# Start-up reordering: the value projection split per batch across two PSUM banks, with its DRAM round trip, and the query-weight centring moved ahead of the key projection

A Trainium2 kernel in raw Bass, reviewed for correctness before it was run.

## The reference

~~~python
import numpy as np
import jax
import jax.numpy as jnp
def _softmax(x, axis=-1):
    return jax.nn.softmax(x, axis=axis)
def _gelu(x):
    return jax.nn.gelu(x, approximate=True)
def _silu(x):
    return jax.nn.silu(x)
def _sigmoid(x):
    return jax.nn.sigmoid(x)
def _layernorm(x, axis=-1, eps=1e-05):
    m = jnp.mean(x, axis=axis, keepdims=True)
    v = jnp.var(x, axis=axis, keepdims=True)
    return (x - m) / jnp.sqrt(v + eps)
def _scatter_add(tgt, idx, src, axis=0):
    return tgt.at[idx].add(src)
def _segment_sum(src, seg, n):
    return jax.ops.segment_sum(src, seg, n)
kernel_name = 'mk_xattn_ffn_d1_seqx_r4_cc687d'
def setup_inputs(seed: int=0):
    np.random.seed(seed)
    _w = jnp.asarray
    def _rec_inputs():
        import jax
        import jax.numpy as jnp
        _rk = jax.random.key(seed)
        x = -0.0002928 + 1 * jax.random.normal(jax.random.fold_in(_rk, 1), (2, 1024, 256), jnp.float32)
        _lenS = 1024 - jax.random.randint(jax.random.fold_in(_rk, 7), (2,), 0, max(1, 1024 // 4) + 1, jnp.int32)
        _lenS2 = 77 - jax.random.randint(jax.random.fold_in(_rk, 8), (2,), 0, max(1, 77 // 4) + 1, jnp.int32)
        _ctx_1024P = jax.random.normal(jax.random.fold_in(_rk, 11), (2, 16, 256), jnp.float32)
        _ctx_1024c = jax.random.dirichlet(jax.random.fold_in(_rk, 511), 0.3 * jnp.ones((16,), jnp.float32), (2, 77))
        _ctx_1024t = jnp.einsum('bsk,bkd->bsd', _ctx_1024c, _ctx_1024P)
        _ctx_1024t = _ctx_1024t * jax.lax.rsqrt(jnp.mean(jnp.square(_ctx_1024t)) + 1e-12) * 0.953939
        ctx_1024 = 2.81802e-05 + 1.00001 * (_ctx_1024t + 0.3 * jax.random.normal(jax.random.fold_in(_rk, 611), (2, 77, 256), jnp.float32))
        return (x, ctx_1024)
    x, ctx_1024 = _rec_inputs()
    def _L0_xattn_setup():
        import jax, jax.numpy as jnp
        import numpy as np
        D_MODEL = 256
        N_HEADS = 16
        HEAD_DIM = D_MODEL // N_HEADS
        key = jax.random.key(seed)
        k1, k2, k3, k4, k5, k6 = jax.random.split(key, 6)
        B, T_q, T_kv = (4, 256, 1024)
        s = 1.0 / np.sqrt(D_MODEL)
        return {'query': jax.random.normal(k1, (B, T_q, D_MODEL), dtype=jnp.float32), 'kv_source': jax.random.normal(k2, (B, T_kv, D_MODEL), dtype=jnp.float32), 'w_q': jax.random.normal(k3, (D_MODEL, D_MODEL), dtype=jnp.float32) * s, 'w_k': jax.random.normal(k4, (D_MODEL, D_MODEL), dtype=jnp.float32) * s, 'w_v': jax.random.normal(k5, (D_MODEL, D_MODEL), dtype=jnp.float32) * s, 'w_o': jax.random.normal(k6, (D_MODEL, D_MODEL), dtype=jnp.float32) * s}
    _L0_xattn_all = _L0_xattn_setup()
    _L0_xattn_in = {k: v for k, v in _L0_xattn_all.items() if k in ('w_q', 'w_k', 'w_v', 'w_o')}
    del _L0_xattn_all
    def _L0_ffn_setup():
        import jax, jax.numpy as jnp
        import numpy as np
        NUM_EXPERTS = 8
        TOP_K = 2
        ROUTE_SCALE = 1.0
        DIM = 256
        HID = 256
        B, S = (2, 1024)
        key = jax.random.key(seed)
        ks = jax.random.split(key, 9)
        sc = 0.05
        return {'x': jax.random.normal(ks[0], (B, S, DIM), dtype=jnp.float32), 'gate_w': jax.random.normal(ks[1], (NUM_EXPERTS, DIM), dtype=jnp.float32) * sc, 'w1': jax.random.normal(ks[2], (NUM_EXPERTS, HID, DIM), dtype=jnp.float32) * sc, 'w2': jax.random.normal(ks[3], (NUM_EXPERTS, DIM, HID), dtype=jnp.float32) * sc, 'w3': jax.random.normal(ks[4], (NUM_EXPERTS, HID, DIM), dtype=jnp.float32) * sc, 'sw1': jax.random.normal(ks[5], (HID, DIM), dtype=jnp.float32) * sc, 'sw2': jax.random.normal(ks[6], (DIM, HID), dtype=jnp.float32) * sc, 'sw3': jax.random.normal(ks[7], (HID, DIM), dtype=jnp.float32) * sc, 'expert_bias': jnp.zeros((NUM_EXPERTS,), dtype=jnp.float32)}
    _L0_ffn_all = _L0_ffn_setup()
    _L0_ffn_in = {k: v for k, v in _L0_ffn_all.items() if k in ('gate_w', 'w1', 'w2', 'w3', 'sw1', 'sw2', 'sw3', 'expert_bias')}
    del _L0_ffn_all
    return {'x': x, 'ctx_1024': ctx_1024, 'L0_xattn_w_q': _L0_xattn_in['w_q'], 'L0_xattn_w_k': _L0_xattn_in['w_k'], 'L0_xattn_w_v': _L0_xattn_in['w_v'], 'L0_xattn_w_o': _L0_xattn_in['w_o'], 'L0_ffn_gate_w': _L0_ffn_in['gate_w'], 'L0_ffn_w1': _L0_ffn_in['w1'], 'L0_ffn_w2': _L0_ffn_in['w2'], 'L0_ffn_w3': _L0_ffn_in['w3'], 'L0_ffn_sw1': _L0_ffn_in['sw1'], 'L0_ffn_sw2': _L0_ffn_in['sw2'], 'L0_ffn_sw3': _L0_ffn_in['sw3'], 'L0_ffn_expert_bias': _L0_ffn_in['expert_bias']}
def reference(x, ctx_1024, L0_xattn_w_q, L0_xattn_w_k, L0_xattn_w_v, L0_xattn_w_o, L0_ffn_gate_w, L0_ffn_w1, L0_ffn_w2, L0_ffn_w3, L0_ffn_sw1, L0_ffn_sw2, L0_ffn_sw3, L0_ffn_expert_bias):
    import jax
    import jax.numpy as jnp
    def _L0_xattn_ref(query, kv_source, w_q, w_k, w_v, w_o):
        import jax, jax.numpy as jnp
        import numpy as np
        D_MODEL = 256
        N_HEADS = 16
        HEAD_DIM = D_MODEL // N_HEADS
        B, T_q, _ = query.shape
        T_kv = kv_source.shape[1]
        q = (query @ w_q.T).reshape(B, T_q, N_HEADS, HEAD_DIM)
        k = (kv_source @ w_k.T).reshape(B, T_kv, N_HEADS, HEAD_DIM)
        v = (kv_source @ w_v.T).reshape(B, T_kv, N_HEADS, HEAD_DIM)
        scale = HEAD_DIM ** (-0.5)
        attn = jax.nn.softmax(jnp.einsum('bqhd,bkhd->bhqk', q, k) * scale, axis=-1)
        out = jnp.einsum('bhqk,bkhd->bqhd', attn, v).reshape(B, T_q, D_MODEL)
        return out @ w_o.T
    def _L0_ffn_ref(x, gate_w, w1, w2, w3, sw1, sw2, sw3, expert_bias):
        import jax, jax.numpy as jnp
        import numpy as np
        NUM_EXPERTS = 8
        TOP_K = 2
        ROUTE_SCALE = 1.0
        DIM = 256
        HID = 256
        B, S = (2, 1024)
        bs, slen, dim = x.shape
        xf = x.reshape(-1, dim)
        scores = jax.nn.sigmoid((xf @ gate_w.T).astype(jnp.float32))
        _, sel = jax.lax.top_k(scores + expert_bias[None, :], TOP_K)
        top_scores = jnp.take_along_axis(scores, sel, axis=1) * ROUTE_SCALE
        flat_sel = sel.reshape(-1)
        order = jnp.argsort(flat_sel, stable=True)
        scores_sorted = top_scores.reshape(-1)[order]
        tok_idx = order // TOP_K
        expert_ids = flat_sel[order]
        routed = xf[tok_idx]
        routed = (routed.astype(jnp.float32) * scores_sorted[:, None]).astype(x.dtype)
        out_r = jnp.zeros_like(routed)
        for e in range(NUM_EXPERTS):
            m = (expert_ids == e)[:, None]
            h = jax.nn.silu(routed @ w1[e].T) * (routed @ w3[e].T)
            out_r = out_r + jnp.where(m, h @ w2[e].T, jnp.zeros((), routed.dtype))
        shared = jax.nn.silu(xf @ sw1.T) * (xf @ sw3.T) @ sw2.T
        out_r = (out_r.astype(jnp.float32) * scores_sorted[:, None]).astype(x.dtype)
        out = shared.at[tok_idx].add(out_r)
        return out.reshape(bs, slen, dim)
    x = x + _L0_xattn_ref(_layernorm(x, axis=-1), ctx_1024, L0_xattn_w_q, L0_xattn_w_k, L0_xattn_w_v, L0_xattn_w_o)
    x = x + _L0_ffn_ref(_layernorm(x, axis=-1), L0_ffn_gate_w, L0_ffn_w1, L0_ffn_w2, L0_ffn_w3, L0_ffn_sw1, L0_ffn_sw2, L0_ffn_sw3, L0_ffn_expert_bias)
    return x
_drawn_inputs = setup_inputs
def setup_inputs(seed=0):
    import zlib
    import numpy as np
    out = dict(_drawn_inputs(seed))
    spreads = {'L0_ffn_expert_bias': (0.0, 0.1)}
    factors = {}
    for name, (base, spread) in spreads.items():
        noise = np.random.default_rng([zlib.crc32(name.encode()), seed]).standard_normal(out[name].shape)
        drawn = base * np.exp(spread * noise) if base else spread * noise
        out[name] = jnp.asarray(drawn.astype(out[name].dtype))
    for name, factor in factors.items():
        out[name] = (out[name] * factor).astype(out[name].dtype)
    return out
~~~

## The kernel before

This version passed the check below.

Parts that the change does not touch are left out, as marked.

~~~python
import numpy as np
import concourse.bass as bass
from concourse import mybir
F32 = mybir.dt.float32
F32R = mybir.dt.float32r
BF16 = mybir.dt.bfloat16
I32 = mybir.dt.int32
U32 = mybir.dt.uint32
ALU = mybir.AluOpType
ACT = mybir.ActivationFunctionType
AXX = mybir.AxisListType.X
P = 128
BATCH, SEQ, DIM = 2, 1024, 256
KEYS, HEADS = 77, 16
HD = DIM // HEADS
TOKENS = BATCH * SEQ
TILES = TOKENS // P
TILES_PER_BATCH = SEQ // P
KT = DIM // P
EXPERTS, TOPK = 8, 2
EPS = 1e-5
BANK = 512
HEADS_PER_BANK = 4
BANK_COLS = HEADS_PER_BANK * KEYS
HALF_COLS = HEADS * KEYS // 2
CHUNKS = -(-HEADS * KEYS // P)
WHOLE_CHUNKS, CHUNK_REST = divmod(HEADS * KEYS, P)
PCOLS = CHUNKS * P
VHEADS = 3
VN = CHUNKS * VHEADS
VW = VHEADS * HD
HV = HD + 1
VALUE_SPLIT = 8
SPLIT_FROM, SPLIT_PARTS = 2, (3, 3, 3, 3, 3, 3, 3, 2, 2, 2)
SCATTERS = {10: (0,), 11: (1,), 12: (2, 3), 14: (4, 5), 15: (6, 7)}
SHARED_SPLIT = {12: (0, 1), 14: (2, 3)}
SPLIT_BESIDE = {2: 6, 3: 7, 4: 8, 13: 9, 17: 10, 21: 11, 25: 12, 48: 13, 49: 14, 50: 15}
HOME = (2, 3, 0, 1, 4, 5, 2, 3, 4, 5, 2, 3, 4, 5, 2, 3)
UP = 2 * DIM
EW = KT * UP + KT * DIM
REGION = TOKENS + P
EXPERT, SCORE, ID_EVEN, ID_ODD = DIM, DIM + 2, DIM + 4, DIM + 5
ROW = DIM + 6
ROW_BUFS = 8
LIST_BUFS = 4
RESULTS = TOPK * TOKENS
TILES_B = TOPK * TOKENS // P + EXPERTS - 1
PART = 512
PARTS = (EXPERTS + 1) * EW // PART
PART_ORDER = tuple(range(EXPERTS * EW // PART, PARTS)) + tuple(range(EXPERTS * EW // PART))
SHARED_PARTS = EW // PART
STAGES = 4
PIECE = 256
GROUPS = ((0, 4), (4, 4), (8, 2), (10, 2), (12, 2), (14, 2))
PROJECTED = (8, 12, 14, 15, 16, 16)
EARLY = 9
ITEMS = TILES + TILES_B
LAST_EXPERT = EARLY + TILES_B - 1
POOL_SUMS = 4
SUM_GROUPS = ((0, 2), (2, 2), (4, 2), (6, 2), (8, 1), (9, 2), (11, 2), (13, 2), (15, 1))
LOGIT_COL, COUNT_COL = DIM, DIM + 32
RANK_COL, PEAK_COL = DIM, DIM
TABLE_LINKS = 13
WARM_UP = 7
TURNED_BANK = (0, 2, 3)
# ... lines 66 to 72 left out
CHOICE, MASKS, PLACES = 4, 5, 6
# ... lines 74 to 97 left out
def layer_kernel(nc, x, xt, ctxt, wqt, wkt, wvt, wot, gatet, bias, wffn, out):
    def sb(name, n, dt=F32):
        return nc.alloc_sbuf_tensor(name, [P, n], dt)
    lists = nc.dram_tensor("lists", [EXPERTS * REGION + P, ROW], F32, kind="Internal").ap()
    results = nc.dram_tensor("results", [RESULTS + 2 * P, DIM], F32, kind="Internal").ap()
    resid = sb("resid", TILES * DIM)
    value_rows = nc.dram_tensor("value_rows", [BATCH, HEADS * KEYS, HD], F32, kind="Internal").ap()
# ... lines 105 to 168 left out
    h_hi, h_lo = sb("h_hi", DIM, F32R), sb("h_lo", DIM, F32R)
    v_raw = hid[0:KEYS, 0:BATCH * DIM]
    v_rows = v_rows0[:, :], act_s[:, 0:CHUNKS * HD]
    is_mine, shares = sb("is_mine", TOPK), sb("shares", TOPK)
    share, place = sb("share", TILES_B), sb("place", TILES_B, I32)
    list_rows = probs[:, 0:LIST_BUFS * ROW]
    y_rows = probs_t[:, 0:2 * DIM]
    passed = probs_t[:, 2 * DIM:2 * DIM + TILES_B * EXPERTS]
    passed_n = probs_t[:, 2 * DIM + TILES_B * EXPERTS:2 * DIM + 2 * TILES_B * EXPERTS]
    sum_tiles = w_hi[:, 0:TILES * TOPK * DIM].bitcast(F32).rearrange("p (t w) -> p t w", t=TILES)
    psum = nc.alloc_psum_tensor("psum", [P, 8 * BANK], F32)
    bank = [psum[:, n * BANK:(n + 1) * BANK] for n in range(8)]
    o_b, q_b, a_b, r_b = bank[4:8]
    hidden_b, ht_b, y_b = (bank[1], bank[0]), bank[3], bank[2]
    score_view = (psum[:, 0:4 * BANK].rearrange("p (g c) -> p g c", g=4)[:, :, 0:BANK_COLS]
                  .rearrange("p g (h k) -> p g h k", k=KEYS))
    s = {name: nc.alloc_semaphore(name) for name in (
        "x0_in x1_in x2_in x3_in xt0_in xt1_in xt2_in xt3_in ctx_in wk_in wq_in wv_in wo_in gate_in bias_in "
        "w_in0 w_in1 w_in2 w_in3 split_hi split_lo "
        "filled masked pads_done k_ps k_high k_low k_masked head_rows v_ps v_out v_stored v_in0 v_in1 v_done "
        "mean_ps centred "
        "ln1_step rstd1_done q_ps q_high q_low s_ps maxed peak_ps peak_out shifted exped pt_ps pt_out "
        "pv_ps inv_done normed at_ps at_out o_ps x1_done ln2_step rstd2_done xn2_done "
        "t2_ps t2_out gate_ps tanh_g route_step rank_ps rank_read place_step dest_done "
        "scat0 scat1 scat2 scat3 scat4 scat5 scat6 scat7 counts_ps counted table_step pad_out "
        "x2_high x2_low b_in0 b_in1 b_in2 b_in3 b_t_ps b_x_high b_x_low b_h_ps b_silu b_hid b_ht_ps b_h_high b_h_low b_y_ps "
        "b_added b_y b_mine b_share b_meta b_out0 b_out1 "
        "c_in0 c_in1 c_in2 c_in3 c_in4 c_in5 c_in6 c_in7 c_in8 c_pool c_first c_sum c_out").split()}
    w_in, scat = [s[f"w_in{n}"] for n in range(STAGES)], [s[f"scat{n}"] for n in range(ROW_BUFS)]
    b_in, b_out = [s[f"b_in{n}"] for n in range(LIST_BUFS)], [s["b_out0"], s["b_out1"]]
    c_in = [s[f"c_in{n}"] for n in range(len(SUM_GROUPS))]
    links_of = [2 + 2 * n + 6 for _, n in GROUPS]
    links_before = [sum(links_of[:g]) for g in range(len(GROUPS))]
    with nc.Block() as block:
        @block.sync
        def _(sp):
            x_tiles = x.rearrange("(t p) d -> p t d", p=P)
            resid_tiles = resid[:, :].rearrange("p (t d) -> p t d", d=DIM)
            xt_tiles, turned = xt.rearrange("p (t d) -> p t d", d=DIM), v3(x_t[:, :], TILES)
            sp.dma_start(wk, wkt).then_inc(s["wk_in"], 16)
            sp.dma_start(turned[:, 0:1, :], xt_tiles[:, 0:1, :]).then_inc(s["xt0_in"], 16)
            sp.dma_start(resid_tiles[:, 0:1, :], x_tiles[:, 0:1, :]).then_inc(s["x0_in"], 16)
            sp.dma_start(turned[:, 1:3, :], xt_tiles[:, 1:3, :]).then_inc(s["xt1_in"], 16)
            sp.dma_start(resid_tiles[:, 1:3, :], x_tiles[:, 1:3, :]).then_inc(s["x1_in"], 16)
            sp.wait_ge(s["v_stored"], 16)
            sp.wait_ge(s["filled"], 17)
            for b in range(BATCH):
                to = v3(v_rows[b], CHUNKS)
                sp.dma_start(to[:, 0:WHOLE_CHUNKS, :], value_rows[b, 0:WHOLE_CHUNKS * P, :]
                             .rearrange("(c p) d -> p c d", p=P)).then_inc(s[f"v_in{b}"], 16)
                sp.dma_start(to[0:CHUNK_REST, WHOLE_CHUNKS, :],
                             value_rows[b, WHOLE_CHUNKS * P:, :]).then_inc(s[f"v_in{b}"], 16)
            sp.dma_start(turned[:, 3:9, :], xt_tiles[:, 3:9, :]).then_inc(s["xt2_in"], 16)
            sp.dma_start(wo[:, :], wot).then_inc(s["wo_in"], 16)
            sp.dma_start(resid_tiles[:, 3:9, :], x_tiles[:, 3:9, :]).then_inc(s["x2_in"], 16)
            for n, part in enumerate(PART_ORDER):
                if n == STAGES:
                    sp.dma_start(turned[:, 9:, :], xt_tiles[:, 9:, :]).then_inc(s["xt3_in"], 16)
                    sp.dma_start(resid_tiles[:, 9:, :], x_tiles[:, 9:, :]).then_inc(s["x3_in"], 16)
                need(sp, s["split_lo"], (n - STAGES + 1) * (PART // PIECE))
                sp.dma_start(w_stage[:, cols(n % STAGES, PART)],
                             wffn[:, cols(part, PART)]).then_inc(w_in[n % STAGES], 16)
            sp.wait_ge(s["pads_done"], 4)
            sp.dma_start(lists[EXPERTS * REGION:, :], pad_rows[:, :]).then_inc(s["pad_out"], 16)
            sp.wait_ge(s["counted"], 1)
            for e in range(EXPERTS):
                n_rows = sp.value_load(counts_i[0:1, e:e + 1])
                sp.dma_start(lists[bass.ds(n_rows + e * REGION, P), :], pad_rows[:, :]).then_inc(s["pad_out"], 16)
# ... lines 237 to 258 left out
        def _(pool):
            fills = ((ident, 0.0), (head_of, 1.0), (mean_of, 1.0 / DIM), (val_mask, 1.0), (upper, 1.0), (ones, 1.0),
                     (silu_table, 0.0), (ones_e, 1.0), (minus_half, -0.5), (row_max, 0.0), (v_rows0, 0.0), (act_s, 0.0))
            for t, value in fills:
                pool.memset(t[:, :], value).then_inc(s["filled"], 1)
            pool.memset(probs[:, HEADS * KEYS:PCOLS], 0.0).then_inc(s["filled"], 1)
            for t, pitch, n in ((iota_e, 1, EXPERTS), (iota_m, P, TILES), (iota_j, 1, TILES_B)):
                pool.iota(t[:, :], pattern=[[pitch, n]], base=0, channel_multiplier=0,
                          allow_small_or_imprecise_dtypes=True).then_inc(s["filled"], 1)
            pool.iota(ids[:, :], pattern=[[P * TOPK, TILES]], base=0, channel_multiplier=TOPK,
                      allow_small_or_imprecise_dtypes=True).then_inc(s["filled"], 1)
            pool.wait_ge(s["filled"], 17)
            def cut(t, op, fill, base, pattern, per_partition):
                pool.affine_select(out=t, in_=t, compare_op=op, fill=fill, base=base, pattern=[pattern],
                                   channel_multiplier=per_partition).then_inc(s["masked"], 1)
            cut(ident[:, :], ALU.not_equal, 1.0, 0, [-1, P], 1)
            cut(head_of[:, :], ALU.is_ge, 0.0, 0, [-HD, 2 * HEADS_PER_BANK], 1)
            pool.wait_ge(s["masked"], 2)
            cut(head_of[:, :], ALU.is_ge, 0.0, HD - 1, [HD, 2 * HEADS_PER_BANK], -1)
            pool.wait_ge(s["masked"], 3)
            pool.tensor_tensor(head_mask[:, :], head_of[:, 0:HEADS_PER_BANK], head_of[:, HEADS_PER_BANK:],
                               ALU.add).then_inc(s["masked"], 1)
            for c in range(CHUNKS):
                cut(val_mask[:, cols(c, VHEADS)], ALU.is_ge, 0.0, P * c - KEYS * head_base(c),
                    [-KEYS, VHEADS], 1)
            pool.wait_ge(s["masked"], 4 + CHUNKS)
            for c in range(CHUNKS):
                cut(val_mask[:, cols(c, VHEADS)], ALU.is_ge, 0.0, KEYS * head_base(c) + KEYS - 1 - P * c,
                    [KEYS, VHEADS], -1)
            cut(upper[:, :], ALU.is_ge, 0.0, -1, [1, P], -1)
            for a, b, value in ((0, ROW, 0.0), (EXPERT, EXPERT + TOPK, -1.0)):
                need(pool, s["pads_done"], 1 if a else 0)
                pool.memset(pad_rows[:, a:b], value).then_inc(s["pads_done"], 1)
            for a, extra in ((ID_EVEN, 0), (ID_ODD, P)):
                pool.iota(pad_rows[:, a:a + 1], pattern=[[0, 1]], base=RESULTS + extra, channel_multiplier=1,
                          allow_small_or_imprecise_dtypes=True).then_inc(s["pads_done"], 1)
            def query_scale(t):
                pool.wait_ge(s["ln1_step"], 3 * (t + 1))
# ... lines 297 to 313 left out
            def low_part(n):
                pool.wait_ge(s["split_hi"], n + 1)
                for piece in range(PART // PIECE):
                    to = bass.ds(PART_ORDER[n] * PART + piece * PIECE, PIECE)
                    of = bass.ds((n % STAGES) * PART + piece * PIECE, PIECE)
                    pool.tensor_tensor(w_lo[:, to], w_stage[:, of], w_hi[:, to].bitcast(F32),
                                       ALU.subtract).then_inc(s["split_lo"], 1)
            query_scale(0)
            for i in range(TILES):
# ... lines 323 to 346 left out
                pool.indirect_dma_start(
                    results, bass.IndirectOffsetOnAxis(ap=place[:, j:j + 1], axis=0),
                    y_rows[:, cols(par)], None).then_inc(b_out[par], 16)
            for g in range(POOL_SUMS):
                t, tiles = SUM_GROUPS[g]
                rows_b = sum_tiles[:, t:t + tiles, :]
                pool.wait_ge(c_in[g], 16)
                for u in range(tiles):
                    pool.tensor_tensor(x2_t[:, cols(t + u)], rows_b[:, u, 0:DIM], rows_b[:, u, DIM:],
                                       ALU.add).then_inc(s["c_pool"], 1)
        @block.scalar
        def _(act):
            act.dma_start(ctx_t, ctxt).then_inc(s["ctx_in"], 16)
            act.dma_start(wq[:, :], wqt).then_inc(s["wq_in"], 16)
            act.dma_start(wv, wvt).then_inc(s["wv_in"], 16)
            act.dma_start(gate[:, :], gatet).then_inc(s["gate_in"], 16)
            act.dma_start(bias_b[:, :], bias.partition_broadcast(P)).then_inc(s["bias_in"], 16)
            def copied(to, source, ready, value, done):
                act.wait_ge(s[ready], value)
                act.activation(to, source, ACT.Copy).then_inc(s[done], 1)
            act.wait_ge(s["k_ps"], 1)
            act.activation(k_raw_hi, r_b[:, 0:2 * BATCH * KEYS], ACT.Copy,
                           scale=float(HD) ** -0.5).then_inc(s["k_high"], 1)
            def peaks(i):
                copied(peak_t[:, :], q_b[:, PEAK_COL:PEAK_COL + P], "peak_ps", i + 1, "peak_out")
            def exponentials(i, g):
                if g == 0:
# ... lines 374 to 378 left out
            def probs_out(i, g):
                n = min(BANK, PCOLS - BANK * g)
                copied(probs_t[:, BANK * g:BANK * g + n], bank[TURNED_BANK[g]][:, 0:n], "pt_ps", 3 * i + g + 1, "pt_out")
            def high_parts(parts):
                for n in parts:
# ... lines 384 to 422 left out
            def step_b(n):
                copied(h_hi[:, :], ht_b[:, 0:DIM], "b_ht_ps", n + 1, "b_h_high")
                if n + 3 < ITEMS and shared_tile(n + 3) is None:
                    x_high(n + 3 - EARLY)
                if n + 2 < ITEMS:
                    silu(n + 2)
                beside = split_beside(n)
                if beside is not None:
                    shared_high(beside)
                if shared_tile(n) is None:
                    j = n - EARLY
                    act.wait_ge(s["b_y_ps"], n + 1)
                    need(act, b_out[j % 2], (j - j % 2) * 8)
                    act.activation(y_rows[:, cols(j % 2)], y_b[:, 0:DIM], ACT.Copy,
                                   scale=share[:, j:j + 1]).then_inc(s["b_y"], 1)
            copied(q_hi[:, :], q_b[:, 0:DIM], "q_ps", 1, "q_high")
            copied(v_raw, o_b[0:KEYS, 0:BATCH * DIM], "v_ps", 1, "v_out")
            act.wait_ge(s["v_out"], 1)
            act.dma_start(value_rows.rearrange("b (h k) d -> k b h d", k=KEYS),
                          v_raw.rearrange("k (b h d) -> k b h d", b=BATCH, d=HD)).then_inc(s["v_stored"], 16)
            for i in range(TILES):
                if live(i - 3):
                    normed_rows(i - 3)
                if live(i - 4):
                    tokens_t(i - 4)
                high_parts(parts_at(i)[:2])
                for t in SHARED_SPLIT.get(i, ()):
                    shared_high(t)
                peaks(i)
                high_parts(parts_at(i)[2:])
                exponentials(i, 0)
                exponentials(i, 1)
                if live(i + 1):
                    copied(q_hi[:, :], q_b[:, 0:DIM], "q_ps", i + 2, "q_high")
                if live(i - 4):
                    logits(i - 4)
                if live(i - 1):
                    copied(attn_t[:, :], a_b[:, 0:DIM], "at_ps", i, "at_out")
                probs_out(i, 0)
                probs_out(i, 1)
                probs_out(i, 2)
            tokens_t(TILES - 4)
            normed_rows(TILES - 3)
            act.activation(silu_table[:, :], silu_table[:, :], ACT.Silu)
            shared_high(4)
            shared_high(5)
            tokens_t(TILES - 3)
            silu(0)
            normed_rows(TILES - 2)
            copied(attn_t[:, :], a_b[:, 0:DIM], "at_ps", TILES, "at_out")
            logits(TILES - 3)
            tokens_t(TILES - 2)
            silu(1)
            copied(h_hi[:, :], ht_b[:, 0:DIM], "b_ht_ps", 1, "b_h_high")
            normed_rows(TILES - 1)
            silu(2)
            tokens_t(TILES - 1)
            logits(TILES - 1)
            copied(h_hi[:, :], ht_b[:, 0:DIM], "b_ht_ps", 2, "b_h_high")
            silu(3)
            for n in range(2, ITEMS):
                step_b(n)
        @block.vector
        def _(dve):
            tt, stt, ts = dve.tensor_tensor, dve.scalar_tensor_tensor, dve.tensor_scalar
            def values(b):
                dve.wait_ge(s[f"v_in{b}"], 32)
                to = v3(vals[:, cols(b, VN * HV)], VN)
                source = v3(v_rows[b], CHUNKS)
                for h in range(VHEADS):
                    tt(to[:, h::VHEADS, 0:HD], source, val_mask[:, h::VHEADS].unsqueeze(2)
                       .to_broadcast([P, CHUNKS, HD]), ALU.mult).then_inc(s["v_done"], 1)
                dve.tensor_copy(to[:, :, HD:HV], val_mask[:, :].unsqueeze(2)).then_inc(s["v_done"], 1)
            def keys(b):
                for half in range(2):
                    for raw, part in ((k_raw_hi, k_hi), (k_raw_lo, k_lo)):
                        tt(v3(part[:, cols(b * 2 + half, BANK_COLS)], HEADS_PER_BANK),
                           raw[:, cols(half * BATCH + b, KEYS)].bitcast(F32).unsqueeze(1)
                           .to_broadcast([P, HEADS_PER_BANK, KEYS]),
                           head_mask[:, :].unsqueeze(2).to_broadcast([P, HEADS_PER_BANK, KEYS]),
                           ALU.mult).then_inc(s["k_masked"], 1)
            def stats_first(t):
                first_of = {0: "x0_in", 1: "x1_in", 3: "x2_in", 9: "x3_in"}
# ... lines 506 to 514 left out
            def residual(t):
                x1 = resid[:, cols(t)]
                dve.wait_ge(s["o_ps"], t + 1)
                tt(x1, x1, a_b[:, 0:DIM], ALU.add).then_inc(s["x1_done"], 1)
                dve.wait_ge(s["x1_done"], t + 1)
                dve.bn_stats(stats2[:, :], x1).then_inc(s["ln2_step"], 1)
# ... lines 521 to 527 left out
            def divided(t):
                heads = v3(o_b[:, 0:HEADS * HV], HEADS)
                dve.wait_ge(s["pv_ps"], t + 1)
                dve.reciprocal(row_inv[:, :].unsqueeze(2), heads[:, :, HD:HV]).then_inc(s["inv_done"], 1)
                dve.wait_ge(s["inv_done"], t + 1)
                tt(v3(attn[:, :], HEADS), heads[:, :, 0:HD],
                   row_inv[:, :].unsqueeze(2).to_broadcast([P, HEADS, HD]), ALU.mult).then_inc(s["normed"], 1)
            def query_low(t):
                dve.wait_ge(s["q_high"], t + 1)
                tt(q_lo[:, :], q_b[:, 0:DIM], q_hi[:, :].bitcast(F32), ALU.subtract).then_inc(s["q_low"], 1)
            def route_choice(g):
                n, done, w = GROUPS[g][1], links_before[g], GROUPS[g][1] * EXPERTS
# ... lines 540 to 545 left out
                tt(v3(ranked[:, 0:w], n), v3(score[:, 0:w], n),
                   bias_b[:, :].unsqueeze(1).to_broadcast([P, n, EXPERTS]), ALU.add).then_inc(step, 1)
                dve.wait_ge(step, done + 2)
                for u in range(n):
# ... lines 550 to 582 left out
            def ranks_picked(g):
# ... lines 584 to 588 left out
                tt(to, hot, v3(a_b[:, RANK_COL:RANK_COL + w], n).unsqueeze(2)
                   .to_broadcast([P, n, TOPK, EXPERTS]), ALU.mult).then_inc(s["rank_read"], 1)
            def placed(g):
                first, n = GROUPS[g]
                slot, w = first % ROW_BUFS, n * EXPERTS
                meta = rows[:, slot * ROW:(slot + n) * ROW].rearrange("p (t c) -> p t c", t=n)
                to = picked_r[:, 0:2 * w].rearrange("p (t k e) -> p t k e", t=n, k=TOPK)
                dve.tensor_copy(meta[:, :, EXPERT:EXPERT + TOPK], v3(chosen[:, 0:n * TOPK], n)).then_inc(s["place_step"], 1)
                dve.wait_ge(s["rank_read"], g + 1)
                dve.tensor_reduce(v3(ranks2[:, 0:n * TOPK], n), to, axis=AXX, op=ALU.add).then_inc(s["place_step"], 1)
                dve.tensor_copy(meta[:, :, ID_EVEN:ID_ODD + 1],
                                ids[:, first:first + n].unsqueeze(2).to_broadcast([P, n, 2])).then_inc(s["place_step"], 1)
                dve.wait_ge(s["place_step"], 4 * g + 3)
                stt(dest_f[:, 0:n * TOPK], chosen[:, 0:n * TOPK], float(REGION), ranks2[:, 0:n * TOPK],
                    ALU.mult, ALU.add).then_inc(s["place_step"], 1)
                dve.wait_ge(s["place_step"], 4 * g + 4)
                dve.tensor_copy(dest[:, first * TOPK:(first + n) * TOPK],
                                dest_f[:, 0:n * TOPK]).then_inc(s["dest_done"], 1)
            def shared_low(t):
                dve.wait_ge(s["x2_high"], t + 1)
                tt(shared_lo[t], x2_t[:, cols(t)], shared_hi[t].bitcast(F32),
                   ALU.subtract).then_inc(s["x2_low"], 1)
            dve.wait_ge(s["masked"], 1)
            dve.tensor_reduce(head_row[:, :], ident[:, :].rearrange("p (g j) -> p j g", g=4)[:, 0:HEADS_PER_BANK, :],
                              axis=AXX, op=ALU.add).then_inc(s["head_rows"], 1)
            dve.wait_ge(s["head_rows"], 1)
            ts(v3(of_head[:, :], HEADS_PER_BANK), head_row[:, :].unsqueeze(2)
               .to_broadcast([P, HEADS_PER_BANK, KEYS]), -1.0, None, ALU.mult).then_inc(s["head_rows"], 1)
            dve.wait_ge(s["k_high"], 1)
            stt(k_raw_lo, r_b[:, 0:2 * BATCH * KEYS], float(HD) ** -0.5, k_raw_hi.bitcast(F32),
                ALU.mult, ALU.subtract).then_inc(s["k_low"], 1)
            dve.wait_ge(s["mean_ps"], 1)
            tt(v3(wq_c[:, :], KT), v3(wq[:, :], KT), a_b[:, 0:DIM].unsqueeze(1).to_broadcast([P, KT, DIM]),
               ALU.subtract).then_inc(s["centred"], 1)
            dve.wait_ge(s["masked"], 4)
            dve.wait_ge(s["k_low"], 1)
            keys(0)
            query_low(0)
            stats_first(0)
            stats_mean(0)
            stats_variance(0)
            for i in range(TILES):
                dve.wait_ge(s["s_ps"], i + 1)
                if i == 0:
                    dve.wait_ge(s["filled"], 17)
                dve.tensor_reduce(v3(row_max[:, :], 4)[:, :, 0:HEADS_PER_BANK], score_view,
                                  axis=AXX, op=ALU.max).then_inc(s["maxed"], 1)
# ... lines 636 to 653 left out
                if i == 0:
                    dve.wait_ge(s["masked"], 4 + 2 * CHUNKS)
                    values(0)
                if i == 1:
# ... lines 658 to 666 left out
            def x_low(j):
                par = j % 2
                dve.wait_ge(s["b_x_high"], j + 1)
                tt(x2_lo[:, cols(par)], q_b[:, 0:DIM], x2_hi[:, cols(par)].bitcast(F32),
                   ALU.subtract).then_inc(s["b_x_low"], 1)
            def hidden(n):
                par = n % 2
# ... lines 674 to 676 left out
                if shared_tile(n) is not None:
                    tt(to, act_s[:, :], up, ALU.mult).then_inc(s["b_hid"], 1)
                else:
                    j = n - EARLY
                    stt(to, up, share[:, j:j + 1], act_s[:, :], ALU.mult, ALU.mult).then_inc(s["b_hid"], 1)
            def h_low(n):
                dve.wait_ge(s["b_h_high"], n + 1)
                tt(h_lo[:, :], ht_b[:, 0:DIM], h_hi[:, :].bitcast(F32), ALU.subtract).then_inc(s["b_h_low"], 1)
            def shared_added(n):
                dve.wait_ge(s["b_y_ps"], n + 1)
                acc = resid[:, cols(shared_tile(n))]
                tt(acc, acc, y_b[:, 0:DIM], ALU.add).then_inc(s["b_added"], 1)
            def mine(j):
                buf = j % LIST_BUFS
# ... lines 691 to 694 left out
            def my_share(j):
# ... lines 696 to 699 left out
                a += (ID_EVEN, ID_ODD)[j % 2]
                tt(place[:, j:j + 1], list_rows[:, a:a + 1], is_mine[:, 1:2], ALU.add).then_inc(s["b_share"], 1)
                dve.wait_ge(s["b_share"], 2 * (j + 1))
                tt(share[:, j:j + 1], shares[:, 0:1], shares[:, 1:2], ALU.add).then_inc(s["b_meta"], 1)
            def step_b(n):
                h_low(n)
# ... lines 706 to 745 left out
            dve.wait_ge(s["counts_ps"], 1)
            dve.tensor_copy(counts_i[:, :], r_b[:, COUNT_COL:COUNT_COL + EXPERTS]).then_inc(s["counted"], 1)
            dve.tensor_copy(counts[:, :], r_b[:, COUNT_COL:COUNT_COL + EXPERTS]).then_inc(table, 1)
            ranks_picked(last)
            placed(last)
# ... lines 751 to 754 left out
            tt(v3(over[:, :], EXPERTS), counts[:, :].unsqueeze(2).to_broadcast([P, EXPERTS, TILES]),
               iota_m[:, :].unsqueeze(1).to_broadcast([P, EXPERTS, TILES]), ALU.is_gt).then_inc(table, 1)
            step_b(3)
            dve.wait_ge(table, 2)
# ... lines 759 to 763 left out
            tt(v3(passed, TILES_B), iota_j[:, :].unsqueeze(2).to_broadcast([P, TILES_B, EXPERTS]),
               end_tile[:, :].unsqueeze(1).to_broadcast([P, TILES_B, EXPERTS]), ALU.is_ge).then_inc(table, 1)
            step_b(4)
            dve.wait_ge(table, 5)
            dve.tensor_reduce(expert_f[:, :], v3(passed, TILES_B), axis=AXX, op=ALU.add).then_inc(table, 1)
            tt(v3(passed_n, TILES_B), v3(passed, TILES_B),
               n_tiles[:, :].unsqueeze(1).to_broadcast([P, TILES_B, EXPERTS]), ALU.mult).then_inc(table, 1)
            dve.wait_ge(table, 7)
            dve.tensor_reduce(before_f[:, :], v3(passed_n, TILES_B), axis=AXX, op=ALU.add).then_inc(table, 1)
            dve.wait_ge(table, 8)
            tt(row_f[:, :], iota_j[:, :], before_f[:, :], ALU.subtract).then_inc(table, 1)
            dve.wait_ge(table, 9)
            ts(before_f[:, :], expert_f[:, :], float(REGION), None, ALU.mult).then_inc(table, 1)
# ... lines 777 to 781 left out
            def summed(g):
                t, tiles = SUM_GROUPS[g]
                acc, rows_b = v3(resid[:, :], TILES)[:, t:t + tiles, :], sum_tiles[:, t:t + tiles, :]
                if g < POOL_SUMS:
                    dve.wait_ge(s["c_pool"], t + tiles)
                    dve.wait_ge(s["b_added"], t + tiles)
                    tt(acc, acc, v3(x2_t[:, :], TILES)[:, t:t + tiles, :], ALU.add).then_inc(s["c_sum"], 1)
                    return
                dve.wait_ge(c_in[g], 16)
                dve.wait_ge(s["b_added"], t + tiles)
                tt(acc, acc, rows_b[:, :, 0:DIM], ALU.add).then_inc(s["c_first"], 1)
                dve.wait_ge(s["c_first"], g - POOL_SUMS + 1)
                tt(acc, acc, rows_b[:, :, DIM:], ALU.add).then_inc(s["c_sum"], 1)
            for n in range(5, ITEMS):
                step_b(n)
# ... lines 797 to 800 left out
        @block.tensor
        def _(pe):
            mm = pe.matmul
            def product(to, stationary, moving, start=True, stop=True, group=True):
                (ah, al), (bh, bl) = stationary, moving
                mm(to, ah, bl, start=start, stop=False, skip_group_check=not group)
                mm(to, al, bh, start=False, stop=False, skip_group_check=not group)
                return mm(to, ah, bh, start=False, stop=stop and group, skip_group_check=not group)
            def transposed(to, source):
                for kt in range(KT):
                    last = pe.transpose(to[:, cols(kt, P)], source[:, cols(kt, P)], ident[:, :])
                return last
            def values():
                pe.wait_ge(s["wv_in"], 16)
                for b in range(BATCH):
                    for kt in range(KT):
                        last = mm(o_b[0:KEYS, cols(b)], ctx_t[:, cols(kt * BATCH + b, KEYS)], wv[:, cols(kt)],
                                  start=kt == 0, stop=kt == KT - 1)
                last.then_inc(s["v_ps"], 1)
            def queries(t):
                first_of = {0: "xt0_in", 1: "xt1_in", 3: "xt2_in", 9: "xt3_in"}
                if t in first_of:
                    pe.wait_ge(s[first_of[t]], 16)
                need(pe, s["q_low"], t)
                for half in range(2):
                    for kt in range(KT):
                        last = mm(q_b[:, cols(half, P)], wq_c[:, kt * DIM + half * P:kt * DIM + (half + 1) * P],
                                  x_t[:, t * DIM + kt * P:t * DIM + (kt + 1) * P], start=kt == 0, stop=kt == KT - 1)
                last.then_inc(s["q_ps"], 1)
            def scores(t):
                batch = t // TILES_PER_BATCH
                pe.wait_ge(s["q_low"], t + 1)
                if t % TILES_PER_BATCH == 0:
                    pe.wait_ge(s["k_masked"], 4 * (batch + 1))
                for half in range(2):
                    need(pe, s["pt_out"], 3 * t + half - 1)
# ... lines 837 to 845 left out
            def shifted(t):
                pe.wait_ge(s["peak_out"], t + 1)
                if t == 0:
                    pe.wait_ge(s["head_rows"], 2)
                for g in range(4):
                    tile = slice(32 * g, 32 * (g + 1))
# ... lines 852 to 859 left out
            def attended(t, lo=0, hi=CHUNKS):
                batch = t // TILES_PER_BATCH
                if t % TILES_PER_BATCH == 0:
                    pe.wait_ge(s["v_done"], (VHEADS + 1) * (batch + 1))
                for c in range(lo, hi):
                    if c % 4 == 0:
# ... lines 866 to 871 left out
            def attn_transposed(t):
                pe.wait_ge(s["normed"], t + 1)
                need(pe, s["x1_done"], t)
                transposed(a_b, attn).then_inc(s["at_ps"], 1)
            def projected(t):
                if t == 0:
# ... lines 878 to 883 left out
            def normed_transposed(t):
# ... lines 885 to 888 left out
                slot = t % ROW_BUFS
                transposed(r_b, rows[:, slot * ROW:slot * ROW + DIM]).then_inc(s["t2_ps"], 1)
            def gates(t):
                if t == 0:
# ... lines 893 to 895 left out
                for kt in range(KT):
                    last = mm(r_b[:, a:a + EXPERTS], x2_t[:, t * DIM + kt * P:t * DIM + (kt + 1) * P],
                              gate[:, cols(kt, EXPERTS)], start=kt == 0, stop=kt == KT - 1)
                last.then_inc(s["gate_ps"], 1)
            def ranks(g):
# ... lines 901 to 903 left out
                pe.wait_ge(s["route_step"], links_before[g] + links_of[g])
                mm(a_b[:, RANK_COL:RANK_COL + w], upper[:, :], mask[:, first * EXPERTS:first * EXPERTS + w],
                   start=True, stop=False)
                if g:
                    mm(v3(a_b[:, RANK_COL:RANK_COL + w], n), ones[:, :],
                       mask_sum[:, cols(g, EXPERTS)].unsqueeze(1).to_broadcast([P, n, EXPERTS]),
                       start=False, stop=False)
                for u in range(n - 1):
                    left = n - 1 - u
                    last = mm(v3(a_b[:, RANK_COL + (u + 1) * EXPERTS:RANK_COL + w], left), ones[:, :],
                              mask[:, cols(first + u, EXPERTS)].unsqueeze(1).to_broadcast([P, left, EXPERTS]),
                              start=False, stop=u == n - 2)
                last.then_inc(s["rank_ps"], 1)
            def counted():
                mm(r_b[:, COUNT_COL:COUNT_COL + EXPERTS], ones[:, :],
                   mask_sum[:, cols(len(GROUPS), EXPERTS)]).then_inc(s["counts_ps"], 1)
            pe.wait_ge(s["filled"], 3)
            for _ in range(WARM_UP):
                mm(bank[0][:, 0:P], mean_of[:, :], mean_of[:, :])
            pe.wait_ge(s["ctx_in"], 16)
            pe.wait_ge(s["wk_in"], 16)
            for half in range(2):
                for kt in range(KT):
                    last = mm(r_b[:, cols(half, BATCH * KEYS)],
                              wk[:, kt * DIM + half * P:kt * DIM + (half + 1) * P],
                              ctx_t[:, cols(kt, BATCH * KEYS)], start=kt == 0, stop=kt == KT - 1)
            last.then_inc(s["k_ps"], 1)
            pe.wait_ge(s["wq_in"], 16)
            for kt in range(KT):
                last = mm(a_b[:, 0:DIM], mean_of[:, :], wq[:, cols(kt)], start=kt == 0, stop=kt == KT - 1)
            last.then_inc(s["mean_ps"], 1)
            pe.wait_ge(s["centred"], 1)
            queries(0)
            values()
            for i in range(TILES):
                scores(i)
                if live(i - 1):
                    attended(i - 1, 0, VALUE_SPLIT)
                if i == 0:
                    pe.wait_ge(s["masked"], 1)
                    pe.wait_ge(s["filled"], 17)
                peaks(i)
                if live(i - 1):
                    attended(i - 1, VALUE_SPLIT, CHUNKS)
                shifted(i)
                g = group_ending(i - PLACES)
                if g is not None:
                    ranks(g)
                if live(i + 1):
                    queries(i + 1)
                if live(i - 4):
                    gates(i - 4)
                pe.wait_ge(s["exped"], 2 * i + 1)
                probs_transposed(i, 0, 4)
                if live(i - 1):
                    attn_transposed(i - 1)
                pe.wait_ge(s["exped"], 2 * i + 2)
                probs_transposed(i, 4, CHUNKS)
                if live(i - 3):
                    normed_transposed(i - 3)
                if live(i - 1):
                    projected(i - 1)
            def rows_transposed(j):
# ... lines 967 to 1041 left out
_OUT = ((BATCH, SEQ, DIM), "float32")
# ... lines 1043 to 1045 left out
def kernel(**inputs):
# ... lines 1047 to 1070 left out
    args = [nc.dram_tensor(n, v.shape, mybir.dt.from_np(v.dtype), kind="ExternalInput").ap()
            for n, v in arrays.items()]
    out = nc.dram_tensor("out_x", (TOKENS, DIM), mybir.dt.from_np(np.dtype(_OUT[1])), kind="ExternalOutput").ap()
# ... lines 1074 to 1077 left out
~~~

## The change

The change shortens the path to the first attention tile. The query weights are loaded first and the mean product for their centring stands before the key projection, so that the centring does not wait behind the key work. Only batch 0's values are projected up front, in `o_b`. Batch 1's values are projected during tile 0 in `r_b`, which is idle then, and go through `value_rows` with their own store semaphore, because they are not needed until tile 8.

~~~diff
--- before.py
+++ after.py
@@ -184,9 +184,9 @@
                   .rearrange("p g (h k) -> p g h k", k=KEYS))
     s = {name: nc.alloc_semaphore(name) for name in (
         "x0_in x1_in x2_in x3_in xt0_in xt1_in xt2_in xt3_in ctx_in wk_in wq_in wv_in wo_in gate_in bias_in "
         "w_in0 w_in1 w_in2 w_in3 split_hi split_lo "
-        "filled masked pads_done k_ps k_high k_low k_masked head_rows v_ps v_out v_stored v_in0 v_in1 v_done "
+        "filled masked pads_done k_ps k_high k_low k_masked head_rows v_ps v_out v_stored0 v_stored1 v_in0 v_in1 v_done "
         "mean_ps centred "
         "ln1_step rstd1_done q_ps q_high q_low s_ps maxed peak_ps peak_out shifted exped pt_ps pt_out "
         "pv_ps inv_done normed at_ps at_out o_ps x1_done ln2_step rstd2_done xn2_done "
         "t2_ps t2_out gate_ps tanh_g route_step rank_ps rank_read place_step dest_done "
@@ -209,19 +209,21 @@
             sp.dma_start(turned[:, 0:1, :], xt_tiles[:, 0:1, :]).then_inc(s["xt0_in"], 16)
             sp.dma_start(resid_tiles[:, 0:1, :], x_tiles[:, 0:1, :]).then_inc(s["x0_in"], 16)
             sp.dma_start(turned[:, 1:3, :], xt_tiles[:, 1:3, :]).then_inc(s["xt1_in"], 16)
             sp.dma_start(resid_tiles[:, 1:3, :], x_tiles[:, 1:3, :]).then_inc(s["x1_in"], 16)
-            sp.wait_ge(s["v_stored"], 16)
-            sp.wait_ge(s["filled"], 17)
-            for b in range(BATCH):
+            def value_rows_in(b):
+                sp.wait_ge(s[f"v_stored{b}"], 16)
                 to = v3(v_rows[b], CHUNKS)
                 sp.dma_start(to[:, 0:WHOLE_CHUNKS, :], value_rows[b, 0:WHOLE_CHUNKS * P, :]
                              .rearrange("(c p) d -> p c d", p=P)).then_inc(s[f"v_in{b}"], 16)
                 sp.dma_start(to[0:CHUNK_REST, WHOLE_CHUNKS, :],
                              value_rows[b, WHOLE_CHUNKS * P:, :]).then_inc(s[f"v_in{b}"], 16)
+            sp.wait_ge(s["filled"], 17)
+            value_rows_in(0)
             sp.dma_start(turned[:, 3:9, :], xt_tiles[:, 3:9, :]).then_inc(s["xt2_in"], 16)
             sp.dma_start(wo[:, :], wot).then_inc(s["wo_in"], 16)
             sp.dma_start(resid_tiles[:, 3:9, :], x_tiles[:, 3:9, :]).then_inc(s["x2_in"], 16)
+            value_rows_in(1)
             for n, part in enumerate(PART_ORDER):
                 if n == STAGES:
                     sp.dma_start(turned[:, 9:, :], xt_tiles[:, 9:, :]).then_inc(s["xt3_in"], 16)
                     sp.dma_start(resid_tiles[:, 9:, :], x_tiles[:, 9:, :]).then_inc(s["x3_in"], 16)
@@ -355,10 +357,10 @@
                     pool.tensor_tensor(x2_t[:, cols(t + u)], rows_b[:, u, 0:DIM], rows_b[:, u, DIM:],
                                        ALU.add).then_inc(s["c_pool"], 1)
         @block.scalar
         def _(act):
+            act.dma_start(wq[:, :], wqt).then_inc(s["wq_in"], 16)
             act.dma_start(ctx_t, ctxt).then_inc(s["ctx_in"], 16)
-            act.dma_start(wq[:, :], wqt).then_inc(s["wq_in"], 16)
             act.dma_start(wv, wvt).then_inc(s["wv_in"], 16)
             act.dma_start(gate[:, :], gatet).then_inc(s["gate_in"], 16)
             act.dma_start(bias_b[:, :], bias.partition_broadcast(P)).then_inc(s["bias_in"], 16)
             def copied(to, source, ready, value, done):
@@ -435,12 +437,14 @@
                     need(act, b_out[j % 2], (j - j % 2) * 8)
                     act.activation(y_rows[:, cols(j % 2)], y_b[:, 0:DIM], ACT.Copy,
                                    scale=share[:, j:j + 1]).then_inc(s["b_y"], 1)
             copied(q_hi[:, :], q_b[:, 0:DIM], "q_ps", 1, "q_high")
-            copied(v_raw, o_b[0:KEYS, 0:BATCH * DIM], "v_ps", 1, "v_out")
-            act.wait_ge(s["v_out"], 1)
-            act.dma_start(value_rows.rearrange("b (h k) d -> k b h d", k=KEYS),
-                          v_raw.rearrange("k (b h d) -> k b h d", b=BATCH, d=HD)).then_inc(s["v_stored"], 16)
+            def values_stored(b, source):
+                copied(v_raw[:, cols(b)], source[0:KEYS, 0:DIM], "v_ps", b + 1, "v_out")
+                act.wait_ge(s["v_out"], b + 1)
+                act.dma_start(value_rows[b].rearrange("(h k) d -> k h d", k=KEYS),
+                              v_raw[:, cols(b)].rearrange("k (h d) -> k h d", d=HD)).then_inc(s[f"v_stored{b}"], 16)
+            values_stored(0, o_b)
             for i in range(TILES):
                 if live(i - 3):
                     normed_rows(i - 3)
                 if live(i - 4):
@@ -453,8 +457,10 @@
                 exponentials(i, 0)
                 exponentials(i, 1)
                 if live(i + 1):
                     copied(q_hi[:, :], q_b[:, 0:DIM], "q_ps", i + 2, "q_high")
+                if i == 0:
+                    values_stored(1, r_b)
                 if live(i - 4):
                     logits(i - 4)
                 if live(i - 1):
                     copied(attn_t[:, :], a_b[:, 0:DIM], "at_ps", i, "at_out")
@@ -613,14 +619,14 @@
                               axis=AXX, op=ALU.add).then_inc(s["head_rows"], 1)
             dve.wait_ge(s["head_rows"], 1)
             ts(v3(of_head[:, :], HEADS_PER_BANK), head_row[:, :].unsqueeze(2)
                .to_broadcast([P, HEADS_PER_BANK, KEYS]), -1.0, None, ALU.mult).then_inc(s["head_rows"], 1)
+            dve.wait_ge(s["mean_ps"], 1)
+            tt(v3(wq_c[:, :], KT), v3(wq[:, :], KT), a_b[:, 0:DIM].unsqueeze(1).to_broadcast([P, KT, DIM]),
+               ALU.subtract).then_inc(s["centred"], 1)
             dve.wait_ge(s["k_high"], 1)
             stt(k_raw_lo, r_b[:, 0:2 * BATCH * KEYS], float(HD) ** -0.5, k_raw_hi.bitcast(F32),
                 ALU.mult, ALU.subtract).then_inc(s["k_low"], 1)
-            dve.wait_ge(s["mean_ps"], 1)
-            tt(v3(wq_c[:, :], KT), v3(wq[:, :], KT), a_b[:, 0:DIM].unsqueeze(1).to_broadcast([P, KT, DIM]),
-               ALU.subtract).then_inc(s["centred"], 1)
             dve.wait_ge(s["masked"], 4)
             dve.wait_ge(s["k_low"], 1)
             keys(0)
             query_low(0)
@@ -809,14 +815,14 @@
             def transposed(to, source):
                 for kt in range(KT):
                     last = pe.transpose(to[:, cols(kt, P)], source[:, cols(kt, P)], ident[:, :])
                 return last
-            def values():
-                pe.wait_ge(s["wv_in"], 16)
-                for b in range(BATCH):
-                    for kt in range(KT):
-                        last = mm(o_b[0:KEYS, cols(b)], ctx_t[:, cols(kt * BATCH + b, KEYS)], wv[:, cols(kt)],
-                                  start=kt == 0, stop=kt == KT - 1)
+            def values(b, to):
+                if b == 0:
+                    pe.wait_ge(s["wv_in"], 16)
+                for kt in range(KT):
+                    last = mm(to[0:KEYS, 0:DIM], ctx_t[:, cols(kt * BATCH + b, KEYS)], wv[:, cols(kt)],
+                              start=kt == 0, stop=kt == KT - 1)
                 last.then_inc(s["v_ps"], 1)
             def queries(t):
                 first_of = {0: "xt0_in", 1: "xt1_in", 3: "xt2_in", 9: "xt3_in"}
                 if t in first_of:
@@ -919,23 +925,23 @@
                    mask_sum[:, cols(len(GROUPS), EXPERTS)]).then_inc(s["counts_ps"], 1)
             pe.wait_ge(s["filled"], 3)
             for _ in range(WARM_UP):
                 mm(bank[0][:, 0:P], mean_of[:, :], mean_of[:, :])
+            pe.wait_ge(s["wq_in"], 16)
+            for kt in range(KT):
+                last = mm(a_b[:, 0:DIM], mean_of[:, :], wq[:, cols(kt)], start=kt == 0, stop=kt == KT - 1)
+            last.then_inc(s["mean_ps"], 1)
             pe.wait_ge(s["ctx_in"], 16)
             pe.wait_ge(s["wk_in"], 16)
             for half in range(2):
                 for kt in range(KT):
                     last = mm(r_b[:, cols(half, BATCH * KEYS)],
                               wk[:, kt * DIM + half * P:kt * DIM + (half + 1) * P],
                               ctx_t[:, cols(kt, BATCH * KEYS)], start=kt == 0, stop=kt == KT - 1)
             last.then_inc(s["k_ps"], 1)
-            pe.wait_ge(s["wq_in"], 16)
-            for kt in range(KT):
-                last = mm(a_b[:, 0:DIM], mean_of[:, :], wq[:, cols(kt)], start=kt == 0, stop=kt == KT - 1)
-            last.then_inc(s["mean_ps"], 1)
             pe.wait_ge(s["centred"], 1)
             queries(0)
-            values()
+            values(0, o_b)
             for i in range(TILES):
                 scores(i)
                 if live(i - 1):
                     attended(i - 1, 0, VALUE_SPLIT)
@@ -950,8 +956,10 @@
                 if g is not None:
                     ranks(g)
                 if live(i + 1):
                     queries(i + 1)
+                if i == 0:
+                    values(1, r_b)
                 if live(i - 4):
                     gates(i - 4)
                 pe.wait_ge(s["exped"], 2 * i + 1)
                 probs_transposed(i, 0, 4)
~~~

## The check

The check is the build for the chip, then a run in the instruction-level simulator with its race detector on. The run must end, and the outputs must be finite and agree with the reference within bounds. The ways it can end:

A. it passes
B. a data race: two accesses to the same memory (SBUF, PSUM or DRAM) that nothing orders, a PSUM bank conflict among them
C. a semaphore race: a wait that different increments can meet, or an increment or clear that is not ordered with a wait and can change what the wait sees
D. deadlock or hang: instructions wait on each other for ever, whether the build finds the cycle, the simulator stops, or the run times out
E. NaN or inf turns up in an output or on the way
F. wrong values: finite, but they differ from the reference by more than the check allows
G. a read of memory that was never written or still holds another tile's data, or an access out of bounds
H. the build refuses the kernel: no space, an operand or instruction that the hardware rules do not allow, or a check of the builder such as low-precision accumulation
I. the chip stops the program with an error

## The review, before the run

**Deadlock through SP.** This is the riskiest new edge. `value_rows_in(1)` makes SP wait on `v_stored1` before it issues any `w_stage` load.
- ACT issues that store in tile 0, after `high_parts(parts_at(0))`, `peaks(0)`, both `exponentials` and the `q_hi` copy. If tile 0 had weight parts to split, ACT would wait on `w_in` and SP on ACT.
- `SPLIT_FROM` is 2 and `SPLIT_PARTS` sums to 27, which equals `PARTS` = 9*1536/512. The splits should therefore fall in tiles 2 to 11, with none in tile 0. The body of `parts_at` is not shown.
- `SHARED_SPLIT` starts at 12. The loads `xt2_in`, `wo_in` and `x2_in` are issued before the block.
- PE reaches `values(1, r_b)` after `queries(1)`, which needs only `xt1_in` and `q_low` >= 1. It comes before PE's wait for `exped`, so no cycle appears.

**Bank `r_b`.** The key projection writes columns 0:308. ACT reads them for `k_raw_hi`, and DVE for `k_raw_lo`.
- `values(1, r_b)` overwrites columns 0:256. Before it, `scores(0)` waits `k_masked` >= 4. `keys(0)` makes exactly 2*2 increments, after `dve.wait_ge(s["k_low"], 1)`, and that read followed `k_high`. Both readers are finished.
- ACT reads the new values after `v_ps` >= 2.
- The next writer is `normed_transposed(0)` in tile 3. PE has by then waited on tile 1's `exped`, which ACT produces after its explicit `v_out` >= 2 wait. No bank collision is possible.
- `start=kt == 0` opens a fresh group over finished data. By the Trainium skill's PSUM page this clears the written bits for the bank's touched quadrants, and no other group is open there.

**Banks `o_b` and `a_b`.** `attended(0)` waits `v_done` >= 4, reached through `v_in0`, `v_stored0` and `v_out` >= 1, so ACT's read of `o_b` is over. The mean in `a_b` is read by DVE before `centred`. PE waits on `centred` before `queries(0)`, and nothing else has used that bank.

**Semaphore counts.**
- `v_ps` and `v_out` rise by 1 per batch, against waits of `b + 1`.
- Each `v_stored{b}` has one DMA of 16 and one wait of 16. Separate semaphores are right, since the DMA page says only the full increment proves that the data landed.
- `v_in{b}` gets 2*16 against 32. `filled` is 12+1+3+1 = 17.
- The DVE swap adds no cycle: `mean_ps` needs only `wq_in` and `filled`, and `k_high` needs only `k_ps`.

**DRAM and SBUF reuse.** The store of `value_rows[1]` and the load of `value_rows[0]` are disjoint. The `v_raw` halves are columns 0:256 and 256:512, so ACT's second copy does not touch the first store's source. DVE's `values(b)` waits on `v_in{b}`, which also orders later writers of `hid` behind both stores.

**Longer lifetimes.** This place deserves the least trust. `ctx_t` and `wv` are now read until the middle of tile 0, and both look like views of larger buffers whose definitions are not shown.
- A host of `w_stage` is safe, because its loads follow `v_stored1`.
- A host of `rows`, `w_hi` or `w_lo` is safe, because it is first written in tile 2 or later, after ACT's `v_out` wait.
- A host of `probs`, `hid` or `x_t` tiles 3 to 8 would now race.
- `wq_c` is likewise written before `wk` is known to be consumed. It appears to be a tensor of its own.
- The placement of `value_rows_in(1)` before the `w_stage` loop fits an author who kept these lifetimes in view.

**Shapes and numerics.** `value_rows[b]` viewed as `k h d` is 77x16x16, matching `v_raw[:, cols(b)]`. The last chunk takes 80 rows, and the remainder was zeroed by memset. The arithmetic is unchanged. An unseen line that still names `v_stored` would stop the build, but the old round trip used it only in the edited places.

Chances: A 0.73, B 0.10, C 0.02, D 0.06, E 0.01, F 0.03, G 0.02, H 0.02, I 0.01.

Forecast: A

## The result

The version passed the check. It also gave the right result on a Trainium2 chip.

## An earlier try

An earlier version of this change failed with a semaphore race:

~~~text
SemaphoreRace: Activation (I-1386) increments semaphore 131:v_stored from 16 to 32 and is not ordered after SP (I-59)'s wait for it >= 16, which can be met by Activation (I-1374) (incremented it to 16) and also by this update: on hardware the wait may pass after either.
~~~

From that version to this one:

~~~diff
--- before.py
+++ after.py
@@ -179,19 +179,19 @@
     psum = nc.alloc_psum_tensor("psum", [P, 8 * BANK], F32)
     bank = [psum[:, n * BANK:(n + 1) * BANK] for n in range(8)]
     o_b, q_b, a_b, r_b = bank[4:8]
     hidden_b, ht_b, y_b = (bank[1], bank[0]), bank[3], bank[2]
     score_view = (psum[:, 0:4 * BANK].rearrange("p (g c) -> p g c", g=4)[:, :, 0:BANK_COLS]
                   .rearrange("p g (h k) -> p g h k", k=KEYS))
     s = {name: nc.alloc_semaphore(name) for name in (
         "x0_in x1_in x2_in x3_in xt0_in xt1_in xt2_in xt3_in ctx_in wk_in wq_in wv_in wo_in gate_in bias_in "
         "w_in0 w_in1 w_in2 w_in3 split_hi split_lo "
-        "filled masked pads_done k_ps k_high k_low k_masked head_rows v_ps v_out v_stored v_in0 v_in1 v_done "
+        "filled masked pads_done k_ps k_high k_low k_masked head_rows v_ps v_out v_stored0 v_stored1 v_in0 v_in1 v_done "
         "mean_ps centred "
         "ln1_step rstd1_done q_ps q_high q_low s_ps maxed peak_ps peak_out shifted exped pt_ps pt_out "
         "pv_ps inv_done normed at_ps at_out o_ps x1_done ln2_step rstd2_done xn2_done "
         "t2_ps t2_out gate_ps tanh_g route_step rank_ps rank_read place_step dest_done "
         "scat0 scat1 scat2 scat3 scat4 scat5 scat6 scat7 counts_ps counted table_step pad_out "
         "x2_high x2_low b_in0 b_in1 b_in2 b_in3 b_t_ps b_x_high b_x_low b_h_ps b_silu b_hid b_ht_ps b_h_high b_h_low b_y_ps "
         "b_added b_y b_mine b_share b_meta b_out0 b_out1 "
         "c_in0 c_in1 c_in2 c_in3 c_in4 c_in5 c_in6 c_in7 c_in8 c_pool c_first c_sum c_out").split()}
     w_in, scat = [s[f"w_in{n}"] for n in range(STAGES)], [s[f"scat{n}"] for n in range(ROW_BUFS)]
@@ -205,19 +205,19 @@
             x_tiles = x.rearrange("(t p) d -> p t d", p=P)
             resid_tiles = resid[:, :].rearrange("p (t d) -> p t d", d=DIM)
             xt_tiles, turned = xt.rearrange("p (t d) -> p t d", d=DIM), v3(x_t[:, :], TILES)
             sp.dma_start(wk, wkt).then_inc(s["wk_in"], 16)
             sp.dma_start(turned[:, 0:1, :], xt_tiles[:, 0:1, :]).then_inc(s["xt0_in"], 16)
             sp.dma_start(resid_tiles[:, 0:1, :], x_tiles[:, 0:1, :]).then_inc(s["x0_in"], 16)
             sp.dma_start(turned[:, 1:3, :], xt_tiles[:, 1:3, :]).then_inc(s["xt1_in"], 16)
             sp.dma_start(resid_tiles[:, 1:3, :], x_tiles[:, 1:3, :]).then_inc(s["x1_in"], 16)
             def value_rows_in(b):
-                sp.wait_ge(s["v_stored"], 16 * (b + 1))
+                sp.wait_ge(s[f"v_stored{b}"], 16)
                 to = v3(v_rows[b], CHUNKS)
                 sp.dma_start(to[:, 0:WHOLE_CHUNKS, :], value_rows[b, 0:WHOLE_CHUNKS * P, :]
                              .rearrange("(c p) d -> p c d", p=P)).then_inc(s[f"v_in{b}"], 16)
                 sp.dma_start(to[0:CHUNK_REST, WHOLE_CHUNKS, :],
                              value_rows[b, WHOLE_CHUNKS * P:, :]).then_inc(s[f"v_in{b}"], 16)
             sp.wait_ge(s["filled"], 17)
             value_rows_in(0)
             sp.dma_start(turned[:, 3:9, :], xt_tiles[:, 3:9, :]).then_inc(s["xt2_in"], 16)
             sp.dma_start(wo[:, :], wot).then_inc(s["wo_in"], 16)
@@ -436,19 +436,19 @@
                     act.wait_ge(s["b_y_ps"], n + 1)
                     need(act, b_out[j % 2], (j - j % 2) * 8)
                     act.activation(y_rows[:, cols(j % 2)], y_b[:, 0:DIM], ACT.Copy,
                                    scale=share[:, j:j + 1]).then_inc(s["b_y"], 1)
             copied(q_hi[:, :], q_b[:, 0:DIM], "q_ps", 1, "q_high")
             def values_stored(b, source):
                 copied(v_raw[:, cols(b)], source[0:KEYS, 0:DIM], "v_ps", b + 1, "v_out")
                 act.wait_ge(s["v_out"], b + 1)
                 act.dma_start(value_rows[b].rearrange("(h k) d -> k h d", k=KEYS),
-                              v_raw[:, cols(b)].rearrange("k (h d) -> k h d", d=HD)).then_inc(s["v_stored"], 16)
+                              v_raw[:, cols(b)].rearrange("k (h d) -> k h d", d=HD)).then_inc(s[f"v_stored{b}"], 16)
             values_stored(0, o_b)
             for i in range(TILES):
                 if live(i - 3):
                     normed_rows(i - 3)
                 if live(i - 4):
                     tokens_t(i - 4)
                 high_parts(parts_at(i)[:2])
                 for t in SHARED_SPLIT.get(i, ()):
                     shared_high(t)
~~~

## Why

**One store semaphore per batch.** The earlier try decides this place. It had both stores of `value_rows` increment `v_stored`, and SP waited for `16 * (b + 1)`. The tool reported that the increment "from 16 to 32 ... is not ordered after SP (I-59)'s wait for it >= 16".

The shown code agrees. ACT's second store waits for `v_out` >= 2, which needs `v_ps` >= 2, and so PE's `values(1, r_b)` in trip `i == 0`. PE's way there passes waits such as `q_low`, `k_masked`, `peak_out` and `xt1_in`. None of the shown waits on that path needs `v_in0`. PE first needs `v_in0`, through `v_done`, in `attended(0)`, which runs in trip `i == 1`. So SP may still be at its first wait when the second store starts to count.

The hazard is more than formal. By the Trainium skill's DMA page ("DMA: Bandwidth & Descriptors"), a DMA runs on up to 16 engines that finish separately, and the semaphore counts them. Two transfers on one semaphore can therefore make up 16 between them before the first has fully landed. With `s[f"v_stored{b}"]` each semaphore has one store of 16 and one wait for 16. The shown diff between the two versions changes only the semaphore list, that wait and that `then_inc`.

**Reuse of `r_b`.** The key projection fills columns 0:308. ACT reads them into `k_raw_hi` and DVE into `k_raw_lo`. `values(1, r_b)` overwrites columns 0:256.

What protects it is `pe.wait_ge(s["k_masked"], 4 * (batch + 1))` in `scores(0)`. `keys(0)` makes four increments after `dve.wait_ge(s["k_low"], 1)`, and `k_low` follows `k_high`.

The place of the call matters. DVE now computes `centred` before it reads `r_b` for `k_raw_lo`, so PE's wait on `centred` no longer implies that this read is over. A call to `values(1, r_b)` beside `values(0, o_b)`, before `scores(0)`, would leave the two unordered (not run).

**The new values leave `r_b` in time.** ACT waits for `v_out` >= 2 in trip 0, before its exponentials of trip 1. PE waits for `exped` in trip 1, and in the code shown first returns to `r_b` with `normed_transposed(0)` in trip 3.

**SP's order.** In code order SP comes to `value_rows_in(1)` before the `w_stage` loop. ACT's `values_stored(1, r_b)` stands in trip 0. The constant `SPLIT_FROM` is 2, and the parts sum to 27, which equals `PARTS`. So by the constants (the body of `parts_at` is not shown) ACT needs no weight part before it has issued the store that SP waits for. The loads PE needs for `queries(1)` stand before that wait in SP's stream. The run ended, which agrees. Had the splits begun in trip 0, ACT would have waited for `w_in` before the store, and SP for `v_stored1` before the load (not run).

**The centring.** PE's mean product stands after `pe.wait_ge(s["filled"], 3)`, and `mean_of` is the third fill. Its wait for `wq_in` stays. DVE takes `mean_ps` first, as PE now produces it first. Had only PE's side moved, the run would still be expected to end, since neither product waits for DVE; DVE would only centre later (not run).

**Not settled.** `ctx_t` and `wv` are now read until trip 0. Their buffers' definitions are left out, so the passing run, not the code shown, says that no early writer overlaps them. Nothing above measures whether the change saves time.

## On a chip

The simulator's pass leaves the chip's own timing open, and one right result on a Trainium2 chip, as here, shows the runs made rather than every order in which the DMA increments could arrive. The ordering by separate `v_stored0` and `v_stored1` does not depend on that timing; this rests on the code and on the tool message's own words, "on hardware the wait may pass after either".

## The review in hindsight

The forecast was right. The step that counted most was the line "Each `v_stored{b}` has one DMA of 16 and one wait of 16", because the version with one shared semaphore is the one that failed.

The reason given there was thin. It said that only the full increment proves the data landed, but the shared version also waited for full multiples of 16. The missing step is that ACT's second store is not ordered after SP's first wait, so either store's increments can meet it. This could be read from the code: no shown wait on the path to `v_ps` >= 2 needs `v_in0`.

The `r_b` argument was sound on the code shown: it found `k_masked` >= 4 as the guard and counted its four increments to DVE's read of the bank. It did not remark that `centred` had ceased to imply that read, which is what makes the position of the call matter.

The deadlock check used the right numbers: `SPLIT_FROM`, the sum of 27, and SP's order. Naming the longer lifetimes of `ctx_t` and `wv` as least trusted was fair, and the run did not bear the doubt out.

## What to carry to other kernels

When one DMA is split into two that are waited for separately, give each its own semaphore, or show that the second is issued only after a wait for the first has passed; raising the wait value from 16 to 32 is not enough by itself. When independent steps on one engine are swapped, list what each later wait used to imply by program order, and find the new line that guards every bank that is reused.
